# A change to a kernel

A Trainium2 kernel in raw Bass. Each change is traced through the code before it is run; then its result is given, and at the end why.

## The inputs

From the reference program:

~~~python
kernel_name = 'mk_seq_postln_d1_jaxref_r8_d7ed37'
~~~

The reference program's inputs, by name, type and shape:

~~~text
L0_attn_x: float32 [4, 1024, 128]
L0_attn_W_in: float32 [128, 416]
L0_attn_conv_k: float32 [4, 1, 160]
L0_attn_theta: float32 [1, 1, 32, 4, 8]
L0_attn_decay_slopes: float32 [28]
L0_attn_anchor_slopes: float32 [4]
L0_attn_score_scale: float32 [32]
L0_attn_W_re: float32 [4, 4]
L0_attn_W_im: float32 [4, 4]
L0_attn_norm_scale: float32 [8]
L0_attn_W_out: float32 [128, 128]
L0_ffn_router_w: float32 [8, 128]
L0_ffn_w_fc: float32 [8, 512, 128]
L0_ffn_w_proj: float32 [8, 128, 512]
L0_ffn_shared_fc: float32 [512, 128]
L0_ffn_shared_proj: float32 [128, 512]
~~~

## The kernel

This version passes the check below. Parts that the changes do not touch are left out, as marked.

~~~python
from contextlib import ExitStack
import concourse.bass as bass
from concourse import mybir
ALU = mybir.AluOpType
ACT = mybir.ActivationFunctionType
AX = mybir.AxisListType
F32 = mybir.dt.float32
F32R = mybir.dt.float32r
I32 = mybir.dt.int32
U32 = mybir.dt.uint32
P = 128
D = 128
B, L = 4, 1024
TPB = L // P
NT = B * TPB
K, H, M, KQ = 32, 4, 8, 4
REP = K // KQ
KH = K * H
HM = H * M
NF = KH * M
TAPS = 4
HALO = TAPS - 1
E, FF = 8, 512
FC = FF // P
NE = E + 1
GT = 4
BLANK = 4
KG = 64
GK = KH // KG
U = 4
NG = NT // GT
NTOK = B * L
SG = NG // 2
NCONST = 22 + GK * M + KG + TAPS * KH
ROWS = 256
TILES = (2 * NTOK + E * (ROWS - 1)) // ROWS
REGION = NTOK
TABLE = E * REGION + E * ROWS
RW = D + 2
NOWHERE = 1 << 20
ROUND = 12582912.0
TURN = 6.283185
HALF_PI = 1.5707963267948966
EPS = 1e-5
def build(nc, x, x_T, w_mem, w_query, consts, dist, tabs, W_out, router_T, w_up, w_down, out):
    ctx = ExitStack()
    def sb(name, shape, dt=F32):
        return ctx.enter_context(nc.sbuf_tensor(name, shape, dt))
    with ctx:
# ... lines 50 to 56 left out
        table = nc.dram_tensor("table_scratch", (TABLE, RW), F32, kind="Internal").ap()
        pick_dram = nc.dram_tensor("pick_scratch", (2 * NTOK, D), F32, kind="Internal").ap()
# ... lines 59 to 61 left out
def memory(nc, x_T, w_mem, w_query, consts_d, dist_d, tabs, W_out, router_T, x,
           x_tok, y_all, ident, tri, rows, w_out, routerT, table):
    with ExitStack() as c:
        def sb(name, shape, dt=F32):
            return c.enter_context(nc.sbuf_tensor("memory_" + name, shape, dt))
        def ps(name, shape):
            return c.enter_context(nc.psum_tensor("memory_" + name, shape, F32))
        def sem(name):
            return c.enter_context(nc.semaphore("memory_" + name))
        QK = KQ * HM
# ... lines 72 to 156 left out
        HL = L // 2
        FILLS = TABLE // (P * BLANK)
        CHUNKS = ((0, 256), (256, 512), (512, 1024))
# ... lines 160 to 162 left out
        INVERT = {4: 0, 8: 1, 12: 2, 16: 3, 20: 4, 24: 5, 28: 6, 30: 7}
        slope, score, taps_s = consts[:, 0:1], consts[:, 1:2], consts[:, 2:6]
# ... lines 165 to 169 left out
        def _(s):
            s.dma_start(w_in[:], w_mem).then_inc(w_arrived, 16)
            a, e = CHUNKS[0]
            s.dma_start(xT[:, :, HALO + a:HALO + e], x_T[:, :, a:e]).then_inc(x_in[0], 16)
            s.dma_start(dist[:, 0:e], dist_d[:, 0:e]).then_inc(dist_in[0], 16)
            s.dma_start(ident[:], tabs[:, 0:P]).then_inc(tabs_in, 16)
            s.dma_start(tri[:], tabs[:, P:2 * P]).then_inc(tabs_in, 16)
            s.dma_start(wq_raw[:], w_query).then_inc(wq_in, 16)
            for n in range(1, 3):
                a, e = CHUNKS[n]
                s.dma_start(xT[:, :, HALO + a:HALO + e], x_T[:, :, a:e]).then_inc(x_in[n], 16)
            s.dma_start(dist[:, CHUNKS[0][1]:], dist_d[:, CHUNKS[0][1]:]).then_inc(dist_in[1], 16)
            s.dma_start(rows[:], tabs[:, 2 * P:]).then_inc(later_in, 16)
            s.dma_start(w_out[:], W_out).then_inc(later_in, 16)
            s.dma_start(routerT[:], router_T).then_inc(later_in, 16)
            for b in range(B):
                s.wait_ge(ph_done, GT * (b + 1))
                s.dma_start(x_tok[:].rearrange("p (j b) d -> p b j d", b=B)[:, b],
                            x[b].rearrange("(j p) d -> p j d", p=P)).then_inc(later_in, 16)
            s.wait_ge(blanked, 1)
            for n in range(FILLS):
                s.wait_ge(ph_done, min(NT, 17 + n // 5))
                s.dma_start(table[n * P * BLANK:(n + 1) * P * BLANK, :].rearrange("(p r) c -> p r c", p=P), blank[:]
                            ).then_inc(table_set, 16)
            s.wait_ge(later_in, 16 * (B + 3))
            s.wait_ge(table_set, 16 * FILLS)
        @block.scalar
        def _(act):
            act.dma_start(consts[:], consts_d).then_inc(consts_in, 16)
            def keep_z(n):
                act.wait_ge(z_done, n + 1)
                a, e = CHUNKS[n]
                nc.scalar.copy(zs[:, HALO + a:HALO + e], z_at[n]).then_inc(z_kept, 1)
            def exp_p(n):
                act.wait_ge(lp_ready, n + 1)
                a, e = CHUNKS[n]
                nc.scalar.activation(pT[:, a:e], lp[:, a:e], ACT.Exp).then_inc(p_exp, 1)
            def keep_p(n):
                act.wait_ge(p_turned, n + 1)
                a, e = CHUNKS[n]
                nc.scalar.copy(p_tok[:, a // P:e // P].rearrange("p j b k -> p (j b k)"), p_at[n]).then_inc(p_kept, 1)
# ... lines 211 to 218 left out
            def q_part(n):
                act.wait_ge(q_done, n + 1)
                if n >= 2:
                    act.wait_ge(prod_done, 4 * (n - 1))
                nc.scalar.copy(query[:, n % 2], pq[:]).then_inc(q_kept, 1)
            def rounding(i):
                act.wait_ge(ph_done, i + 1)
                if i >= U:
                    act.wait_ge(sum_done, 2 * (i - U) + 2)
                nc.scalar.activation(feat[:, i % U, 0], ph[:], ACT.Copy, bias=ROUND).then_inc(rnd_done, 1)
            def sine(i):
                act.wait_ge(frac_done, i + 1)
                nc.scalar.activation(feat[:, i % U, 1], feat[:, i % U, 0], ACT.Abs).then_inc(abs_done, 1)
                nc.scalar.activation(feat[:, i % U, 0], feat[:, i % U, 0], ACT.Sin, scale=TURN)
            def cosine(i):
                act.wait_ge(abs_done, i + 1)
                nc.scalar.activation(feat[:, i % U, 1], feat[:, i % U, 1], ACT.Sin, scale=-TURN, bias=half_pi[:]
                                     ).then_inc(feat_done, 1)
            def last_row(i, h):
                b = i % B
                act.wait_ge(prod_done, 2 * i + 1 + h)
                if i >= B:
                    act.wait_ge(carried[b], 16 * (i // B))
                nc.scalar.copy(last_rows[96:P, b, h * NF:(h + 1) * NF], nsum[96:P, h * NF:(h + 1) * NF]
                               ).then_inc(rows_kept, 1)
            act.wait_ge(soft_in, 1)
            nc.scalar.activation(sp[:, 1:2], sp[:, 0:1], ACT.Exp).then_inc(soft_exp, 1)
            act.wait_ge(th_made, 1)
            nc.scalar.copy(thst[:, 0], th_f[:]).then_inc(th_high, 1)
# ... lines 248 to 284 left out
        @block.gpsimd
        def _(pool):
            n = [0]
            def link(ins):
                n[0] += 1
                ins.then_inc(pchain, 1)
                pool.wait_ge(pchain, n[0])
            pool.wait_ge(consts_in, 16)
            pool.wait_ge(th_scaled, 1)
            nc.gpsimd.tensor_tensor(th_f[:].rearrange("p g (k m) -> p g k m", m=M),
                                    band.unsqueeze(1).unsqueeze(3).broadcast_to([P, GK, KG, M]),
                                    theta4[:].unsqueeze(2).broadcast_to([P, GK, KG, M]), ALU.mult
                                    ).then_inc(th_made, 1)
            pool.wait_ge(th_high, 1)
            pool.wait_ge(th_made, 1)
            nc.gpsimd.tensor_tensor(thst[:, 1], th_f[:], thst[:, 0].bitcast(F32), ALU.subtract).then_inc(th_low, 1)
            pool.wait_ge(coef_done, 1)
            pool.wait_ge(wq_in, 16)
            def by_h(v):
                return v.unsqueeze(1).unsqueeze(3).broadcast_to([P, KQ, H, M])
            def qhm(v):
                return v.rearrange("p (q h m) -> p q h m", q=KQ, h=H)
            re, im = qhm(wq_raw[:, 0]), qhm(wq_raw[:, 1])
            nc.gpsimd.tensor_tensor(qhm(wq[:, 0]), im, by_h(ncoef[:, 0]), ALU.mult)
            nc.gpsimd.tensor_tensor(qhm(wq_t[:, 0]), re, by_h(ncoef[:, 1]), ALU.mult)
            nc.gpsimd.tensor_tensor(qhm(wq[:, 1]), re, by_h(coef[:, 0]), ALU.mult)
            link(nc.gpsimd.tensor_tensor(qhm(wq_t[:, 1]), im, by_h(ncoef[:, 1]), ALU.mult))
            nc.gpsimd.tensor_tensor(wq[:], wq[:], wq_t[:], ALU.add).then_inc(wq_made, 1)
            def weigh(i):
                j, b = i // B, i % B
                pool.wait_ge(feat_done, i + 1)
                pool.wait_ge(p_kept, 1 if j < 2 else 2 if j < 4 else 3)
                pv = p_tok[:, j, b, :].unsqueeze(2).broadcast_to([P, K, HM])
                for h in range(2):
                    v = feat[:, i % U, h].rearrange("p (k c) -> p k c", k=K)
                    last = nc.gpsimd.tensor_tensor(v, v, pv, ALU.mult)
                last.then_inc(wfeat_done, 1)
            def carry(i):
                b = i % B
                pool.wait_ge(wfeat_done, i + 1)
                pool.wait_ge(rows_kept, 2 * (i - B) + 2)
                nc.gpsimd.sem_inc(carry_due, 1)
                pool.dma_start(feat[0:1, i % U].rearrange("p h c -> p (h c)"), last_rows[P - 1:P, b, :],
                               accum_op=ALU.add).then_inc(carried[b], 16)
            def scale(j):
                pool.wait_ge(red_done, GT * (j + 1))
                pool.wait_ge(inverted, j + 1)
                nc.gpsimd.tensor_tensor(
                    y_all[:, GT * j:GT * j + GT, :].rearrange("p b (k h) -> p b k h", h=H),
                    y_raw[:, j % 2].rearrange("p b (k h) -> p b k h", h=H),
                    inv_den[:, j].unsqueeze(3).broadcast_to([P, B, K, H]), ALU.mult).then_inc(y_done, 1)
            for i in range(NT):
                weigh(i)
                if i >= B:
                    carry(i)
                if i % B == 3 and i > B:
                    scale(i // B - 1)
            scale(TPB - 1)
            pool.wait_ge(y_done, TPB)
        @block.tensor
        def _(pe):
            def scores(n):
                pe.wait_ge(x_in[n], 16)
                a, e = CHUNKS[n]
                for b in range(B):
                    last = nc.tensor.matmul(z_at[n][b * K:(b + 1) * K], w_in[:, KH:KH + K],
                                            xT[:, b, HALO + a:HALO + e], start=True, stop=True)
                last.then_inc(z_done, 1)
# ... lines 353 to 369 left out
            def turn_den(h):
                pe.wait_ge(den_done, h + 1)
                pe.wait_ge(q_kept, 3 * h + 2)
                for t in range(0, HL, P):
                    last = nc.tensor.transpose(pq_v[:, t:t + P], den[:, h * HL + t:h * HL + t + P], ident[:])
                last.then_inc(den_turned, 1)
# ... lines 376 to 449 left out
        def _(dve):
            n = [0]
            def link(ins):
                n[0] += 1
                ins.then_inc(dchain, 1)
                dve.wait_ge(dchain, n[0])
# ... lines 456 to 465 left out
            link(nc.vector.tensor_scalar(sp[:, 2:3], slope, -1.0, None, ALU.mult))
            nc.vector.tensor_tensor(sp[:, 0:1], slope, sp[:, 2:3], ALU.min).then_inc(soft_in, 1)
            nc.vector.tensor_scalar(theta4[:].rearrange("p g m -> p (g m)"), theta_c, 0.15915494309189535, None,
                                    ALU.mult).then_inc(th_scaled, 1)
            link(nc.vector.tensor_tensor(coef[:].rearrange("p i h -> p (i h)"), norm8, diag8, ALU.mult))
            nc.vector.tensor_scalar(ncoef[:], coef[:], -1.0, None, ALU.mult).then_inc(coef_done, 1)
            dve.wait_ge(w_arrived, 16)
            nc.vector.tensor_tensor(wconv[:], taps_row, w_in[:, 0:KH].unsqueeze(1).broadcast_to([P, TAPS, KH]),
# ... lines 474 to 506 left out
            def keep_den(h):
                dve.wait_ge(den_turned, h + 1)
                nc.vector.tensor_scalar(inv_den[:, 4 * h:4 * h + 4].rearrange("p j b k -> p (j b k)"), pq_v, 1e-4,
                                        None, ALU.max).then_inc(den_kept, 1)
            def invert(j):
                dve.wait_ge(den_kept, 1 + j // 4)
                v = inv_den[:, j].rearrange("p b k -> p (b k)")
                nc.vector.reciprocal(v, v).then_inc(inverted, 1)
            def k_part(j):
                dve.wait_ge(k_high, j + 1)
# ... lines 517 to 521 left out
            def fraction(i):
                dve.wait_ge(rnd_done, i + 1)
                v = feat[:, i % U, 0]
                nc.vector.scalar_tensor_tensor(v, v, -ROUND, ph[:], ALU.add, ALU.subtract).then_inc(frac_done, 1)
            def read_out(i):
                j, b = i // B, i % B
# ... lines 528 to 567 left out
def mixture(nc, x_tok, y_all, ident, tri, rows, w_out, routerT, w_up, w_down, table, pick_dram, out):
    with ExitStack() as ctx:
        w1 = ctx.enter_context(nc.sbuf_tensor("w1", [P, NE, FF], F32))
        w2 = ctx.enter_context(nc.sbuf_tensor("w2", [P, NE, FC, D], F32))
        expert = ctx.enter_context(nc.sbuf_tensor("expert", [1, TILES], I32))
        start = ctx.enter_context(nc.sbuf_tensor("start", [1, TILES], I32))
# ... lines 574 to 576 left out
def dispatch(nc, x_tok, y_all, ident, tri, rows, w_out, routerT, w_up, w_down, w1, w2, expert, start, table):
    MOST = REGION // ROWS
    with ExitStack() as c:
        def sb(name, shape, dt=F32):
            return c.enter_context(nc.sbuf_tensor("dispatch_" + name, shape, dt))
        def ps(name, shape):
            return c.enter_context(nc.psum_tensor("dispatch_" + name, shape, F32))
        def sem(name):
            return c.enter_context(nc.semaphore("dispatch_" + name))
        xrow = sb("xrow", [P, 2, NT, RW])
        x1T = sb("x1T", [P, NT, P])
        syT = sb("syT", [P, 2, GT * P])
        res = sb("res", [P, GT, D])
        stats = sb("stats", [P, GT, 6])
        mv = sb("mv", [P, GT, 2])
        lnv = sb("lnv", [P, GT])
        root = sb("root", [P, GT])
        newton = sb("newton", [P, 2, GT])
        rstd = sb("rstd", [P, GT])
        eps = sb("eps", [P, 1])
        ones = sb("ones", [P, P])
        off = sb("off", [P, E])
        lg = sb("lg", [P, GT, E])
        best = sb("best", [P, GT, E])
        which = sb("which", [P, GT, E], U32)
        gap = sb("gap", [P, GT])
        ratio = sb("ratio", [P, GT])
        norm = sb("norm", [P, GT])
        hot = sb("hot", [P, 2, 2, GT, E])
        sel = sb("sel", [P, 2, GT, E])
        part = sb("part", [P, E])
        seen = sb("seen", [P, 2, E])
        base = sb("base", [P, GT, E])
        hit = sb("hit", [P, 2, GT, E])
# ... lines 611 to 624 left out
        pr = ps("pr", [P, GT * E + E])
        sph = [ps(f"sph{i}", [P, GT * P]) for i in range(2)]
        spo = ps("spo", [P, GT * D])
        shared_in = sem("shared_in")
        experts_in = sem("experts_in")
        chain = sem("chain")
        eps_set = sem("eps_set")
        ones_set = sem("ones_set")
        silu_done = sem("silu_done")
        yT_done = sem("yT_done")
        yT_kept = sem("yT_kept")
        proj_done = sem("proj_done")
        var_done = sem("var_done")
        ln_done = sem("ln_done")
        root_done = sem("root_done")
        x1_done = sem("x1_done")
        row_done = sem("row_done")
        xT_done = sem("xT_done")
        xT_kept = sem("xT_kept")
        log_done = sem("log_done")
        log_kept = sem("log_kept")
        gap_done = sem("gap_done")
        ratio_done = sem("ratio_done")
# ... lines 648 to 661 left out
        token = rows[:, P:P + NT]
        def group(g):
            return slice(g * GT, (g + 1) * GT)
        @block.sync
        def _(sp):
            sp.dma_start(w1[:, E], w_up[:, E]).then_inc(shared_in, 16)
            sp.dma_start(w2[:, E], w_down[:, E]).then_inc(shared_in, 16)
            for h in range(2):
                v = slice(h * E // 2, (h + 1) * E // 2)
                sp.dma_start(w1[:, v], w_up[:, v]).then_inc(experts_in, 16)
                sp.dma_start(w2[:, v], w_down[:, v]).then_inc(experts_in, 16)
            sp.wait_ge(shared_in, 32)
            sp.wait_ge(experts_in, 64)
        @block.tensor
        def _(pe):
            def turn_y(g):
                pe.wait_ge(silu_done, g + 1)
                if g:
                    pe.wait_ge(yT_kept, g)
                for t in range(GT):
                    last = nc.tensor.transpose(pa[:, t * P:(t + 1) * P], y_all[:, g * GT + t, :], ident[:])
                last.then_inc(yT_done, 1)
            def project(g):
                pe.wait_ge(yT_kept, g + 1)
                if g:
                    pe.wait_ge(x1_done, g)
                for t in range(GT):
                    last = nc.tensor.matmul(pb[:, t * D:(t + 1) * D], syT[:, g % 2, t * P:(t + 1) * P], w_out[:],
                                            start=True, stop=True)
                last.then_inc(proj_done, 1)
            def turn_x(g):
                pe.wait_ge(x1_done, g + 1)
                if g:
                    pe.wait_ge(xT_kept, g)
                for t in range(GT):
                    last = nc.tensor.transpose(px[:, t * P:(t + 1) * P], xrow[:, 0, g * GT + t, 0:D], ident[:])
                last.then_inc(xT_done, 1)
            def route(g):
                pe.wait_ge(xT_kept, g + 1)
                if g:
                    pe.wait_ge(log_kept, g)
                for t in range(GT):
                    last = nc.tensor.matmul(pl[:, t * E:(t + 1) * E], x1T[:, g * GT + t, :], routerT[:],
                                            start=True, stop=True)
                last.then_inc(log_done, 1)
            def rank(g):
                pe.wait_ge(sel_done, g + 1)
                pe.wait_ge(seen_done, g + 1)
                if g:
                    pe.wait_ge(slot_done, g)
                sv = sel[:, g % 2].rearrange("p t e -> p (t e)")
                nc.tensor.matmul(pr[:, 0:GT * E], tri[:], sv, start=True, stop=False)
                for t in range(GT - 1):
                    nc.tensor.matmul(pr[:, (t + 1) * E:GT * E], ones[:],
                                     sel[:, g % 2, t:t + 1, :].broadcast_to([P, GT - 1 - t, E]), start=False, stop=False)
                nc.tensor.matmul(pr[:, 0:GT * E], ones[:],
                                 seen[:, g % 2].unsqueeze(1).broadcast_to([P, GT, E]), start=False, stop=True
                                 ).then_inc(rank_done, 1)
            def total():
                pe.wait_ge(seen_done, NG + 1)
                nc.tensor.matmul(pr[:, GT * E:], ones[:], seen[:, NG % 2], start=True, stop=True).then_inc(total_done, 1)
            def up(g, q):
                n = g * FC + q
                if n >= 2:
                    pe.wait_ge(rel_done, n - 1)
                if n == 0:
                    pe.wait_ge(shared_in, 32)
                nc.tensor.matmul(sph[q % 2][:], w1[:, E, q * P:(q + 1) * P],
                                 x1T[:, group(g), :].rearrange("p t c -> p (t c)"), start=True, stop=True
                                 ).then_inc(up_done, 1)
            def down(g, t):
                if t == 0:
                    pe.wait_ge(hid_done, g * FC + FC)
                    if g:
                        pe.wait_ge(added, g)
                for q in range(FC):
                    last = nc.tensor.matmul(spo[:, t * D:(t + 1) * D], shid[:, g % 2, q, t * P:(t + 1) * P],
                                            w2[:, E, q, :], start=(q == 0), stop=(q == FC - 1))
                if t == GT - 1:
                    last.then_inc(down_done, 1)
            turn_y(0)
            turn_y(1)
            project(0)
            turn_x(0)
            route(0)
            pe.wait_ge(ones_set, 1)
            rank(0)
            for g in range(NG):
                more = g + 1 < NG
                if more and g:
                    turn_y(g + 1)
                up(g, 0)
                if more:
                    project(g + 1)
                up(g, 1)
                up(g, 2)
                up(g, 3)
                if more:
                    turn_x(g + 1)
                    route(g + 1)
                down(g, 0)
                down(g, 1)
                down(g, 2)
                if more:
                    rank(g + 1)
                else:
                    total()
                down(g, 3)
        @block.scalar
        def _(act):
            def silu(g):
                v = y_all[:, group(g), :]
                nc.scalar.activation(v, v, ACT.Silu).then_inc(silu_done, 1)
            def keep_y(g):
                act.wait_ge(yT_done, g + 1)
                if g >= 2:
                    act.wait_ge(proj_done, g - 1)
                nc.scalar.copy(syT[:, g % 2], pa[:]).then_inc(yT_kept, 1)
            def inverse_root(g):
                act.wait_ge(var_done, g + 1)
                nc.scalar.activation(lnv[:], mv[:, :, 1], ACT.Ln, bias=eps[:]).then_inc(ln_done, 1)
                act.wait_ge(ln_done, g + 1)
                nc.scalar.activation(root[:], lnv[:], ACT.Exp, scale=-0.5).then_inc(root_done, 1)
            def second_row(g):
                act.wait_ge(x1_done, g + 1)
                nc.scalar.copy(xrow[:, 1, group(g), 0:D], xrow[:, 0, group(g), 0:D]).then_inc(row_done, 1)
            def keep_x(g):
                act.wait_ge(xT_done, g + 1)
                nc.scalar.copy(x1T[:, group(g), :].rearrange("p t c -> p (t c)"), px[:]).then_inc(xT_kept, 1)
            def exponential(g):
                act.wait_ge(gap_done, g + 1)
                nc.scalar.activation(ratio[:], gap[:], ACT.Exp).then_inc(ratio_done, 1)
            def relu(g, q):
                n = g * FC + q
                act.wait_ge(up_done, n + 1)
                if n >= 2:
                    act.wait_ge(hid_done, n - 1)
                nc.scalar.activation(srel[:, q % 2, :], sph[q % 2][:], ACT.Relu).then_inc(rel_done, 1)
            def square(g, q):
                act.wait_ge(rel_done, g * FC + q + 1)
                if g >= 2:
                    act.wait_ge(down_done, g - 1)
                nc.scalar.activation(shid[:, g % 2, q, :], srel[:, q % 2, :], ACT.Square).then_inc(hid_done, 1)
            silu(0)
            silu(1)
            keep_y(0)
            for g in range(2, NG):
                silu(g)
            act.wait_ge(eps_set, 1)
            inverse_root(0)
            keep_y(1)
            keep_x(0)
            second_row(0)
            exponential(0)
            for g in range(NG):
                more = g + 1 < NG
                if more and g:
                    keep_y(g + 1)
                for q in range(3):
                    relu(g, q)
                    square(g, q)
                if more:
                    inverse_root(g + 1)
                relu(g, 3)
                square(g, 3)
                if more:
                    keep_x(g + 1)
                    second_row(g + 1)
                    exponential(g + 1)
        @block.gpsimd
        def _(pool):
            for g in range(NG):
                pool.wait_ge(row_done, g + 1)
                pool.wait_ge(weight_done, g + 1)
                pool.wait_ge(slot_done, g + 1)
                for n in range(g * GT, (g + 1) * GT):
                    for r in range(2):
                        nc.gpsimd.indirect_dma_start(
                            out=table, in_=xrow[:, r, n, :], in_offset=None,
                            out_offset=bass.IndirectOffsetOnAxis(ap=slot[:, r, n:n + 1], axis=0)
                        ).then_inc(sent[r], 16)
            for r in range(2):
                pool.wait_ge(sent[r], 16 * NT)
        @block.vector
        def _(dve):
            cnt = [0]
            def link(ins):
                cnt[0] += 1
                ins.then_inc(chain, 1)
                dve.wait_ge(chain, cnt[0])
            nc.vector.memset(eps[:], EPS).then_inc(eps_set, 1)
            nc.vector.memset(seen[:], 0.0).then_inc(seen_done, 1)
            nc.vector.memset(ones[:], 1.0).then_inc(ones_set, 1)
            nc.vector.tensor_scalar(off[:], iota8, float(REGION), -1.0, ALU.mult, ALU.add)
            nc.vector.tensor_scalar(steps[:], rows[:, 0:MOST], float(ROWS), None, ALU.mult)
            nc.vector.memset(tiles[:, 1], 1.0)
            for r in range(2):
                last = nc.vector.tensor_scalar(xrow[:, r, :, D:D + 1].bitcast(U32), token.unsqueeze(2), float(r * NTOK),
                                               None, ALU.add)
            link(last)
            def residual(g):
                dve.wait_ge(proj_done, g + 1)
                link(nc.vector.tensor_tensor(res[:].rearrange("p t c -> p (t c)"), pb[:],
                                             x_tok[:, group(g), :].rearrange("p t c -> p (t c)"), ALU.add))
                for t in range(GT):
                    last = nc.vector.bn_stats(stats[:, t, :], res[:, t, :])
                link(last)
                for t in range(GT):
                    last = nc.vector.bn_aggr(mv[:, t, :], stats[:, t, :])
                last.then_inc(var_done, 1)
            def normalise(g):
                dve.wait_ge(root_done, g + 1)
                link(nc.vector.scalar_tensor_tensor(newton[:, 0], mv[:, :, 1], EPS, root[:], ALU.add, ALU.mult))
                link(nc.vector.scalar_tensor_tensor(newton[:, 1], newton[:, 0], -0.5, root[:], ALU.mult, ALU.mult))
                link(nc.vector.scalar_tensor_tensor(rstd[:], newton[:, 1], 1.5, root[:], ALU.add, ALU.mult))
                for t in range(GT):
                    last = nc.vector.tensor_scalar(xrow[:, 0, g * GT + t, 0:D], res[:, t, :], mv[:, t, 0:1],
                                                   rstd[:, t:t + 1], ALU.subtract, ALU.mult)
                last.then_inc(x1_done, 1)
            def choose(g):
                dve.wait_ge(log_done, g + 1)
                nc.vector.tensor_copy(lg[:].rearrange("p t e -> p (t e)"), pl[:]).then_inc(log_kept, 1)
                dve.wait_ge(log_kept, g + 1)
                for t in range(GT):
                    last = nc.vector.max(best[:, t, :], lg[:, t, :])
                link(last)
                nc.vector.tensor_tensor(gap[:], best[:, :, 1], best[:, :, 0], ALU.subtract).then_inc(gap_done, 1)
                for t in range(GT):
                    last = nc.vector.max_index(which[:, t, :], best[:, t, :], lg[:, t, :])
                link(last)
                hv = hot[:, g % 2]
                link(nc.vector.tensor_tensor(hv, iota8.unsqueeze(1).unsqueeze(1).broadcast_to([P, 2, GT, E]),
                                             which[:, :, 0:2].rearrange("p t r -> p r t").unsqueeze(3)
                                             .broadcast_to([P, 2, GT, E]), ALU.is_equal))
                nc.vector.tensor_tensor(sel[:, g % 2], hv[:, 0], hv[:, 1], ALU.add).then_inc(sel_done, 1)
            def count(g):
                dve.wait_ge(sel_done, g + 1)
                link(nc.vector.tensor_reduce(part[:], sel[:, g % 2].rearrange("p t e -> p e t"), AX.X, ALU.add))
                nc.vector.tensor_tensor(seen[:, (g + 1) % 2], seen[:, g % 2], part[:], ALU.add).then_inc(seen_done, 1)
            def place(g):
                dve.wait_ge(rank_done, g + 1)
                link(nc.vector.tensor_tensor(base[:], pr[:, 0:GT * E].rearrange("p (t e) -> p t e", e=E),
                                             off[:].unsqueeze(1).broadcast_to([P, GT, E]), ALU.add))
                link(nc.vector.tensor_tensor(hit[:], base[:].unsqueeze(1).broadcast_to([P, 2, GT, E]), hot[:, g % 2],
                                             ALU.mult))
                link(nc.vector.tensor_reduce(spot[:], hit[:], AX.X, ALU.add))
                nc.vector.tensor_copy(slot[:, :, group(g)], spot[:]).then_inc(slot_done, 1)
            def weigh(g):
                dve.wait_ge(ratio_done, g + 1)
                link(nc.vector.tensor_scalar(norm[:], ratio[:], 1.0, None, ALU.add))
                link(nc.vector.reciprocal(norm[:], norm[:]))
                nc.vector.tensor_copy(xrow[:, 0, group(g), D + 1], norm[:])
                nc.vector.tensor_tensor(xrow[:, 1, group(g), D + 1], ratio[:], norm[:], ALU.mult
                                        ).then_inc(weight_done, 1)
            def add_shared(g):
                dve.wait_ge(down_done, g + 1)
                nc.vector.tensor_tensor(y_all[:, group(g), :], spo[:].rearrange("p (t c) -> p t c", c=D),
                                        xrow[:, 0, group(g), 0:D], ALU.add).then_inc(added, 1)
            def table_of_tiles():
                dve.wait_ge(total_done, 1)
# ... lines 922 to 932 left out
                link(nc.vector.tensor_tensor(skipped[:], rows[:, 0:TILES], skipped[:], ALU.subtract))
                link(nc.vector.tensor_scalar(skipped[:], skipped[:], float(ROWS), None, ALU.mult))
                link(nc.vector.scalar_tensor_tensor(start[:], owner[0:1, :], float(REGION), skipped[0:1, :], ALU.mult,
                                                    ALU.add))
            residual(0)
            normalise(0)
            choose(0)
            place(0)
            weigh(0)
            count(0)
            for g in range(NG):
                if g + 1 < NG:
                    residual(g + 1)
                    normalise(g + 1)
                    choose(g + 1)
                    place(g + 1)
                    weigh(g + 1)
                    count(g + 1)
                else:
                    table_of_tiles()
                add_shared(g)
def routed(nc, ident, w1, w2, expert, start, table, pick_dram):
    HALVES = ROWS // P
    U = 4
    with ExitStack() as c:
        def sb(name, shape, dt=F32):
            return c.enter_context(nc.sbuf_tensor("routed_" + name, shape, dt))
        def ps(name, shape):
            return c.enter_context(nc.psum_tensor("routed_" + name, shape, F32))
        def sem(name):
            return c.enter_context(nc.semaphore("routed_" + name))
# ... lines 964 to 984 left out
        def tiles(front, body):
            front()
            for t in range(TILES):
                body(t, t % U)
        def beyond(t, n):
            return t + n >= TILES
        def early(t, n):
            return t < n
        def passes(t, u, each):
            return (16 * each // U) * (t - u) + 16 * each
        @block.sync
        def _(sp):
            def load(t, u):
                first = sp.value_load(start[0:1, t:t + 1], min_val=0, max_val=TABLE - ROWS)
                if not early(t, U):
                    sp.wait_ge(scattered[u], passes(t - U, u, HALVES))
                sp.dma_start(xg[:, u], table[bass.ds(first, ROWS), :].rearrange("(h p) c -> p h c", p=P)
                             ).then_inc(loaded[u], 16)
            def front():
                for t in range(U):
                    load(t, t)
            def body(t, u):
                if not beyond(t, U):
                    load(t + U, u)
            tiles(front, body)
            for u in range(U):
                sp.wait_ge(loaded[u], 16 * len(range(u, TILES, U)))
        @block.gpsimd
        def _(pool):
            def body(t, u):
                pool.wait_ge(kept, t + 1)
                for h in range(HALVES):
                    nc.gpsimd.indirect_dma_start(
                        out=pick_dram, in_=ob[:, u, h, :], in_offset=None,
                        out_offset=bass.IndirectOffsetOnAxis(ap=xg[:, u, h, D:D + 1].bitcast(U32), axis=0),
                        bounds_check=2 * NTOK - 1, oob_is_err=False).then_inc(scattered[u], 16)
            tiles(lambda: None, body)
            for u in range(U):
                pool.wait_ge(scattered[u], 16 * HALVES * len(range(u, TILES, U)))
        @block.tensor
        def _(pe):
            def turn(t, u):
                pe.wait_ge(loaded[u], passes(t, u, 1))
                if not early(t, 1):
                    pe.wait_ge(x_kept, t)
                for h in range(HALVES):
                    last = nc.tensor.transpose(px[:, h * P:(h + 1) * P], xg[:, u, h, 0:D], ident[:])
                last.then_inc(turned, 1)
            def up(t, u):
                s = u % 2
                pe.wait_ge(x_kept, t + 1)
                pe.wait_ge(w_ready, t + 1)
                for q in range(FC):
                    if q % 2 == 0 and not early(t, 2):
                        pe.wait_ge(rel_done, 2 * (t - 2) + q // 2 + 1)
                    last = nc.tensor.matmul(ph[s][:, q * ROWS:(q + 1) * ROWS], w1c[:, u, q * P:(q + 1) * P], xs[:, s, :],
                                            start=True, stop=True)
                    if q % 2:
                        last.then_inc(up_done, 1)
            def down(t, u):
                s = u % 2
                pe.wait_ge(hid_done, 2 * t + 2)
                if not early(t, 1):
                    pe.wait_ge(kept, t)
                for h in range(HALVES):
                    for q in range(FC):
                        last = nc.tensor.matmul(po[:, h * D:(h + 1) * D],
                                                hid[:, s, q * ROWS + h * P:q * ROWS + (h + 1) * P],
                                                w2c[:, u, q, :], start=(q == 0), stop=(q == FC - 1))
                last.then_inc(down_done, 1)
            def front():
                turn(0, 0)
                turn(1, 1)
                up(0, 0)
            def body(t, u):
                if not beyond(t, 1):
                    up(t + 1, (u + 1) % U)
                if not beyond(t, 2):
                    turn(t + 2, (u + 2) % U)
                down(t, u)
            tiles(front, body)
        @block.scalar
        def _(act):
            def keep_x(t, u):
                act.wait_ge(turned, t + 1)
                if not early(t, 2):
                    act.wait_ge(up_done, 2 * (t - 2) + 2)
                nc.scalar.copy(xs[:, u % 2, :], px[:]).then_inc(x_kept, 1)
            def rectified(t, u):
                s = u % 2
                for h in range(2):
                    o = h * 2 * ROWS
                    act.wait_ge(up_done, 2 * t + h + 1)
                    if not early(t, 1):
                        act.wait_ge(hid_done, 2 * t + h - 1)
                    nc.scalar.activation(rel[:, h, :], ph[s][:, o:o + 2 * ROWS], ACT.Relu).then_inc(rel_done, 1)
            def squared(t, u):
                s = u % 2
                for h in range(2):
                    o = h * 2 * ROWS
                    act.wait_ge(rel_done, 2 * t + h + 1)
                    if h == 0 and not early(t, 2):
                        act.wait_ge(down_done, t - 1)
                    nc.scalar.activation(hid[:, s, o:o + 2 * ROWS], rel[:, h, :], ACT.Square).then_inc(hid_done, 1)
            def front():
                keep_x(0, 0)
                keep_x(1, 1)
                rectified(0, 0)
                squared(0, 0)
            def body(t, u):
                if not beyond(t, 1):
                    rectified(t + 1, (u + 1) % U)
                if not beyond(t, 2):
                    keep_x(t + 2, (u + 2) % U)
                if not beyond(t, 1):
                    squared(t + 1, (u + 1) % U)
            tiles(front, body)
        @block.vector
        def _(dve):
            def weights(t, u):
                e = dve.value_load(expert[0:1, t:t + 1], min_val=0, max_val=E - 1)
                if not early(t, U):
                    dve.wait_ge(down_done, t - U + 1)
                nc.vector.tensor_copy(w1c[:, u], w1[:, bass.ds(e, 1), :].rearrange("p o f -> p (o f)"))
                nc.vector.tensor_copy(w2c[:, u], w2[:, bass.ds(e, 1)].rearrange("p o c d -> p (o c) d")
                                      ).then_inc(w_ready, 1)
            def front():
                for t in range(3):
                    weights(t, t)
            def body(t, u):
                if not beyond(t, 3):
                    weights(t + 3, (u + 3) % U)
                dve.wait_ge(down_done, t + 1)
                if not early(t, U):
                    dve.wait_ge(scattered[u], passes(t - U, u, HALVES))
                for h in range(HALVES):
                    last = nc.vector.tensor_scalar(ob[:, u, h, :], po[:, h * D:(h + 1) * D], xg[:, u, h, D + 1:D + 2],
                                                   None, ALU.mult)
                last.then_inc(kept, 1)
            tiles(front, body)
def finish(nc, y_all, pick_dram, out):
    with ExitStack() as c:
        def sb(name, shape, dt=F32):
            return c.enter_context(nc.sbuf_tensor("finish_" + name, shape, dt))
        def sem(name):
            return c.enter_context(nc.semaphore("finish_" + name))
# ... lines 1131 to 1134 left out
        mv = sb("mv", [P, 2, GT, 2])
# ... lines 1136 to 1138 left out
        eps = sb("eps", [P, 1])
# ... lines 1140 to 1144 left out
        var_done = sem("var_done")
# ... lines 1146 to 1150 left out
        eps_set = sem("eps_set")
# ... lines 1152 to 1154 left out
        def _(sp):
            def load(g):
                for r in range(2):
                    sp.dma_start(pick[:, r, g * GT:(g + 1) * GT, :],
                                 pick_dram[r * NTOK:(r + 1) * NTOK, :].rearrange("(p t) d -> p t d", p=P)
                                 [:, g * GT:(g + 1) * GT, :]).then_inc(picked[g], 16)
            def store(g):
                s = g % 2
                sp.wait_ge(xo_done, g + 1)
                sp.wait_ge(xo_part, g + 1)
                sp.dma_start(out[:, g * P:(g + 1) * P, :].rearrange("b p d -> p b d"), xo[:, s]).then_inc(stored[s], 16)
            for g in range(NG):
                load(g)
            for g in range(NG):
                store(g)
            for i in range(2):
                sp.wait_ge(stored[i], 16 * NG // 2)
        @block.gpsimd
        def _(pool):
            for g in range(NG):
                pool.wait_ge(picked[g], 32)
                if g >= 2:
                    pool.wait_ge(res_done, g - 1)
                nc.gpsimd.tensor_tensor(both[:, g % 2], pick[:, 0, g * GT:(g + 1) * GT, :],
                                        pick[:, 1, g * GT:(g + 1) * GT, :], ALU.add).then_inc(both_done, 1)
        @block.scalar
        def _(act):
            act.wait_ge(eps_set, 1)
            for g in range(NG):
                s = g % 2
                act.wait_ge(var_done, g + 1)
                nc.scalar.activation(std[:, s], mv[:, s, :, 1], ACT.Sqrt, bias=eps[:]).then_inc(std_done, 1)
                act.wait_ge(shift_done, g + 1)
                if g >= 2:
                    act.wait_ge(stored[s], 8 * (g - s))
                for t in range(GT - 1):
                    last = nc.scalar.activation(xo[:, s, t, :], res[:, s, t, :], ACT.Identity,
                                                bias=shift[:, s, t:t + 1], scale=rstd[:, s, t:t + 1])
                last.then_inc(xo_done, 1)
        @block.vector
        def _(dve):
            nc.vector.memset(eps[:], EPS).then_inc(eps_set, 1)
            def add(g):
                s = g % 2
                dve.wait_ge(both_done, g + 1)
                if g >= 2:
                    dve.wait_ge(xo_done, g - 1)
                    dve.wait_ge(xo_part, g - 1)
                nc.vector.tensor_tensor(res[:, s], both[:, s], y_all[:, g * GT:(g + 1) * GT, :], ALU.add
                                        ).then_inc(res_done, 1)
            def measure(g):
                s = g % 2
                dve.wait_ge(res_done, g + 1)
                for t in range(GT):
                    last = nc.vector.bn_stats(stats[:, s, t, :], res[:, s, t, :])
                last.then_inc(stats_done, 1)
                dve.wait_ge(stats_done, g + 1)
                for t in range(GT):
                    last = nc.vector.bn_aggr(mv[:, s, t, :], stats[:, s, t, :])
                last.then_inc(var_done, 1)
            def invert(g):
                s = g % 2
                dve.wait_ge(std_done, g + 1)
                nc.vector.reciprocal(rstd[:, s], std[:, s]).then_inc(rstd_done, 1)
                dve.wait_ge(rstd_done, g + 1)
                nc.vector.scalar_tensor_tensor(shift[:, s], mv[:, s, :, 0], -1.0, rstd[:, s], ALU.mult, ALU.mult
                                               ).then_inc(shift_done, 1)
                if g >= 2:
                    dve.wait_ge(stored[s], 8 * (g - s))
                t = GT - 1
                nc.vector.tensor_scalar(xo[:, s, t, :], res[:, s, t, :], mv[:, s, t, 0:1], rstd[:, s, t:t + 1],
                                        ALU.subtract, ALU.mult).then_inc(xo_part, 1)
            add(0)
            measure(0)
            for g in range(NG):
                if g + 1 < NG:
                    add(g + 1)
                invert(g)
                if g + 1 < NG:
                    measure(g + 1)
def kernel(**inputs):
# ... lines 1236 to 1240 left out
    def flat(name):
        return np.asarray(inputs["L0_attn_" + name], np.float32)
    def ffn(name):
        return np.asarray(inputs["L0_ffn_" + name], np.float32)
    x, W_in, conv = flat("x"), flat("W_in"), flat("conv_k")[:, 0]
    consts = np.zeros((P, NCONST), np.float32)
    consts[:, 0] = np.tile(np.concatenate([flat("decay_slopes"), flat("anchor_slopes")]), B)
    consts[:, 1] = np.tile(flat("score_scale"), B)
    consts[:, 2:6] = np.tile(conv[:, KH:KH + K].T, (B, 1))
# ... lines 1250 to 1252 left out
    consts[:, 22:38] = np.tile(flat("theta").reshape(GK, KG, M).transpose(1, 0, 2).reshape(KG, GK * M), (2, 1))
    consts[:, 38:102] = np.tile(np.eye(KG), (2, 1))
# ... lines 1255 to 1262 left out
    down = np.concatenate([ffn("w_proj"), ffn("shared_proj")[None]])
# ... lines 1264 to 1277 left out
    args = [nc.dram_tensor(n, a.shape, mb.dt.float32, kind="ExternalInput").ap() for n, a in arrays.items()]
    out = nc.dram_tensor("out", (B, L, D), mb.dt.float32, kind="ExternalOutput").ap()
# ... lines 1280 to 1283 left out
~~~

## The check

Each version is built for the chip and then run in the instruction-level simulator with its race detector on. The run must end, and the outputs must be finite and agree with the reference within bounds. A version can fail by a data race, a semaphore race, a deadlock, NaN or inf, wrong values, a read of memory that it has not written, or a refusal by the build. The simulator fills memory that was never written with NaN and refuses most reads of bytes that still belong to an earlier tile. The race detector takes semaphore waits and drains, with what follows from them, as order. Queue order serves between TensorE's matmuls and transposes, except in the row-tile case below; on another engine it does not order a compute instruction's write after an earlier compute instruction's read, whatever the distance. It also counts as data races, when nothing orders them, two engines on one PSUM bank and 32-partition quadrant, reads included; two matmuls from different row tiles of one tiling mode into one bank and quadrant; and two Pool instructions in which different Q7 cores both read or both write the same 16 partitions, the cores being counted from each operand's start partition. A wait on an engine's compute instruction covers its earlier compute instructions. Most reads of SBUF or PSUM bytes last written under another tensor's name are refused, padding included.

## Change 1, to the kernel above

~~~diff
--- before.py
+++ after.py
@@ -589,11 +589,9 @@
         res = sb("res", [P, GT, D])
         stats = sb("stats", [P, GT, 6])
         mv = sb("mv", [P, GT, 2])
-        lnv = sb("lnv", [P, GT])
         root = sb("root", [P, GT])
         newton = sb("newton", [P, 2, GT])
         rstd = sb("rstd", [P, GT])
-        eps = sb("eps", [P, 1])
         ones = sb("ones", [P, P])
         off = sb("off", [P, E])
         lg = sb("lg", [P, GT, E])
@@ -601,7 +599,6 @@
         which = sb("which", [P, GT, E], U32)
         gap = sb("gap", [P, GT])
         ratio = sb("ratio", [P, GT])
-        norm = sb("norm", [P, GT])
         hot = sb("hot", [P, 2, 2, GT, E])
         sel = sb("sel", [P, 2, GT, E])
         part = sb("part", [P, E])
@@ -628,14 +625,12 @@
         shared_in = sem("shared_in")
         experts_in = sem("experts_in")
         chain = sem("chain")
-        eps_set = sem("eps_set")
         ones_set = sem("ones_set")
         silu_done = sem("silu_done")
         yT_done = sem("yT_done")
         yT_kept = sem("yT_kept")
         proj_done = sem("proj_done")
         var_done = sem("var_done")
-        ln_done = sem("ln_done")
         root_done = sem("root_done")
         x1_done = sem("x1_done")
         row_done = sem("row_done")
@@ -684,7 +679,7 @@
             def project(g):
                 pe.wait_ge(yT_kept, g + 1)
                 if g:
-                    pe.wait_ge(x1_done, g)
+                    pe.wait_ge(var_done, g)
                 for t in range(GT):
                     last = nc.tensor.matmul(pb[:, t * D:(t + 1) * D], syT[:, g % 2, t * P:(t + 1) * P], w_out[:],
                                             start=True, stop=True)
@@ -742,31 +737,30 @@
             turn_y(0)
             turn_y(1)
             project(0)
+            project(1)
             turn_x(0)
             route(0)
             pe.wait_ge(ones_set, 1)
             rank(0)
             for g in range(NG):
-                more = g + 1 < NG
-                if more and g:
-                    turn_y(g + 1)
+                if g + 2 < NG:
+                    turn_y(g + 2)
+                if g + 1 < NG:
+                    turn_x(g + 1)
                 up(g, 0)
-                if more:
-                    project(g + 1)
+                if g + 2 < NG:
+                    project(g + 2)
+                if g + 1 < NG:
+                    route(g + 1)
                 up(g, 1)
                 up(g, 2)
                 up(g, 3)
-                if more:
-                    turn_x(g + 1)
-                    route(g + 1)
-                down(g, 0)
-                down(g, 1)
-                down(g, 2)
-                if more:
+                if g + 1 < NG:
                     rank(g + 1)
                 else:
                     total()
-                down(g, 3)
+                for t in range(GT):
+                    down(g, t)
         @block.scalar
         def _(act):
             def silu(g):
@@ -777,20 +771,15 @@
                 if g >= 2:
                     act.wait_ge(proj_done, g - 1)
                 nc.scalar.copy(syT[:, g % 2], pa[:]).then_inc(yT_kept, 1)
-            def inverse_root(g):
-                act.wait_ge(var_done, g + 1)
-                nc.scalar.activation(lnv[:], mv[:, :, 1], ACT.Ln, bias=eps[:]).then_inc(ln_done, 1)
-                act.wait_ge(ln_done, g + 1)
-                nc.scalar.activation(root[:], lnv[:], ACT.Exp, scale=-0.5).then_inc(root_done, 1)
             def second_row(g):
                 act.wait_ge(x1_done, g + 1)
                 nc.scalar.copy(xrow[:, 1, group(g), 0:D], xrow[:, 0, group(g), 0:D]).then_inc(row_done, 1)
             def keep_x(g):
                 act.wait_ge(xT_done, g + 1)
                 nc.scalar.copy(x1T[:, group(g), :].rearrange("p t c -> p (t c)"), px[:]).then_inc(xT_kept, 1)
-            def exponential(g):
+            def slope(g):
                 act.wait_ge(gap_done, g + 1)
-                nc.scalar.activation(ratio[:], gap[:], ACT.Exp).then_inc(ratio_done, 1)
+                nc.scalar.activation(ratio[:], gap[:], ACT.Tanh, scale=0.5).then_inc(ratio_done, 1)
             def relu(g, q):
                 n = g * FC + q
                 act.wait_ge(up_done, n + 1)
@@ -805,36 +794,44 @@
             silu(0)
             silu(1)
             keep_y(0)
+            keep_y(1)
             for g in range(2, NG):
                 silu(g)
-            act.wait_ge(eps_set, 1)
-            inverse_root(0)
-            keep_y(1)
             keep_x(0)
             second_row(0)
-            exponential(0)
+            slope(0)
+            second_row(1)
             for g in range(NG):
-                more = g + 1 < NG
-                if more and g:
-                    keep_y(g + 1)
-                for q in range(3):
-                    relu(g, q)
-                    square(g, q)
-                if more:
-                    inverse_root(g + 1)
+                if g + 2 < NG:
+                    keep_y(g + 2)
+                if g + 1 < NG:
+                    keep_x(g + 1)
+                relu(g, 0)
+                square(g, 0)
+                relu(g, 1)
+                square(g, 1)
+                if g + 1 < NG:
+                    slope(g + 1)
+                relu(g, 2)
+                square(g, 2)
                 relu(g, 3)
                 square(g, 3)
-                if more:
-                    keep_x(g + 1)
-                    second_row(g + 1)
-                    exponential(g + 1)
+                if g + 2 < NG:
+                    second_row(g + 2)
         @block.gpsimd
         def _(pool):
+            def inverse_root(g):
+                pool.wait_ge(var_done, g + 1)
+                nc.gpsimd.tensor_scalar(root[:], mv[:, :, 1], EPS, -0.5, ALU.add, ALU.pow).then_inc(root_done, 1)
+            inverse_root(0)
+            inverse_root(1)
             for g in range(NG):
                 pool.wait_ge(row_done, g + 1)
                 pool.wait_ge(weight_done, g + 1)
                 pool.wait_ge(slot_done, g + 1)
                 for n in range(g * GT, (g + 1) * GT):
+                    if n == g * GT + 2 and g + 2 < NG:
+                        inverse_root(g + 2)
                     for r in range(2):
                         nc.gpsimd.indirect_dma_start(
                             out=table, in_=xrow[:, r, n, :], in_offset=None,
@@ -849,7 +846,6 @@
                 cnt[0] += 1
                 ins.then_inc(chain, 1)
                 dve.wait_ge(chain, cnt[0])
-            nc.vector.memset(eps[:], EPS).then_inc(eps_set, 1)
             nc.vector.memset(seen[:], 0.0).then_inc(seen_done, 1)
             nc.vector.memset(ones[:], 1.0).then_inc(ones_set, 1)
             nc.vector.tensor_scalar(off[:], iota8, float(REGION), -1.0, ALU.mult, ALU.add)
@@ -885,7 +881,7 @@
                 for t in range(GT):
                     last = nc.vector.max(best[:, t, :], lg[:, t, :])
                 link(last)
-                nc.vector.tensor_tensor(gap[:], best[:, :, 1], best[:, :, 0], ALU.subtract).then_inc(gap_done, 1)
+                nc.vector.tensor_tensor(gap[:], best[:, :, 0], best[:, :, 1], ALU.subtract).then_inc(gap_done, 1)
                 for t in range(GT):
                     last = nc.vector.max_index(which[:, t, :], best[:, t, :], lg[:, t, :])
                 link(last)
@@ -908,10 +904,8 @@
                 nc.vector.tensor_copy(slot[:, :, group(g)], spot[:]).then_inc(slot_done, 1)
             def weigh(g):
                 dve.wait_ge(ratio_done, g + 1)
-                link(nc.vector.tensor_scalar(norm[:], ratio[:], 1.0, None, ALU.add))
-                link(nc.vector.reciprocal(norm[:], norm[:]))
-                nc.vector.tensor_copy(xrow[:, 0, group(g), D + 1], norm[:])
-                nc.vector.tensor_tensor(xrow[:, 1, group(g), D + 1], ratio[:], norm[:], ALU.mult
+                nc.vector.tensor_scalar(xrow[:, 0, group(g), D + 1], ratio[:], 0.5, 0.5, ALU.mult, ALU.add)
+                nc.vector.tensor_scalar(xrow[:, 1, group(g), D + 1], ratio[:], -0.5, 0.5, ALU.mult, ALU.add
                                         ).then_inc(weight_done, 1)
             def add_shared(g):
                 dve.wait_ge(down_done, g + 1)
@@ -936,15 +930,20 @@
                                                     ALU.add))
             residual(0)
             normalise(0)
+            residual(1)
             choose(0)
+            normalise(1)
             place(0)
             weigh(0)
             count(0)
             for g in range(NG):
+                if g + 2 < NG:
+                    residual(g + 2)
                 if g + 1 < NG:
-                    residual(g + 1)
-                    normalise(g + 1)
                     choose(g + 1)
+                if g + 2 < NG:
+                    normalise(g + 2)
+                if g + 1 < NG:
                     place(g + 1)
                     weigh(g + 1)
                     count(g + 1)
~~~

### Trace

1. Hunks in order.
 - Allocations: lnv, eps, norm, eps_set and ln_done are removed.
 - project(g) waits on var_done instead of x1_done (bank pb).
 - PE order: project(1) moves up front; turn_y/project run two groups ahead, and turn_x, route, rank and down are regrouped (pa, pb, px, pl, pr, sph, spo).
 - ScalarE: inverse_root goes; exponential becomes slope (Tanh, scale 0.5, into ratio); keep_y(1) and second_row(1) move up; the loop order changes.
 - Pool: inverse_root(g) writes root from mv[:, :, 1] by add and pow, incrementing root_done.
 - VectorE: eps memset removed, gap operands swapped, weigh written from tanh, residual two groups ahead (res, stats, mv).

2. Removed names. In dispatch, eps was read only by the removed Ln, lnv only by the removed Exp, norm only in weigh. finish opens its own `eps` and `eps_set`. No printed reader remains.

3. pb under project. project(1) waits `pe.wait_ge(var_done, g)`, so var_done >= 1, after `pe.wait_ge(yT_kept, 2)`. The reader of pb is residual(0)'s tensor_tensor, which is linked before bn_stats and bn_aggr, and bn_aggr increments var_done. The read is therefore finished when project(1) writes. The same holds for project(2) with var_done >= 2, and for project(NG-1) = project(7) with var_done >= 7. NG is 32/4 = 8. pb is safe.

4. What else did the old x1_done wait carry? In the old project(1), x1_done >= 1 meant that normalise(0) had finished, so proj_done >= 2 implied that res had been read. The new project(1) needs only var_done >= 1 and yT_kept >= 2. Question: does anything now order the writes of res after its last readers? res is one buffer, `res = sb("res", [P, GT, D])`.

5. VectorE prologue. It is `residual(0)`, `normalise(0)`, `residual(1)`.
 - normalise(0) ends with four `nc.vector.tensor_scalar(xrow[:, 0, g * GT + t, 0:D], res[:, t, :], mv[:, t, 0:1], rstd...)`, the last followed by `last.then_inc(x1_done, 1)`. They are not linked. The preceding link waits cover only the three newton steps.
 - residual(1) starts with `dve.wait_ge(proj_done, 2)` and then writes all of res in its tensor_tensor. Its link comes after that write.
 - proj_done = 2 comes from project(1), whose sources are yT_kept >= 2 (keep_y(1) on ScalarE, after yT_done 2 and silu) and var_done >= 1 (the end of residual(0)). turn_x(0), the first PE instruction to wait on x1_done, is issued after project(1). No chain from x1_done reaches proj_done 2.
 So the write of res[:, 0:4, :] follows four earlier VectorE reads of the same bytes with queue order alone. The check says that queue order on an engine other than TensorE does not order a write after an earlier read. The Trainium skill's Vector engine page likewise says that the DRAIN is not a data-visibility fence. This is a data race at group 1.

6. The other VectorE writes in residual(1). stats and mv are written after the link on its tensor_tensor. A wait on an engine's compute instruction covers its earlier compute instructions, so the normalise(0) reads of mv are done. Only res is exposed.

7. The same place in later trips. In loop trip g, residual(g+2) follows normalise(g+1). For g = 0, normalise(1) is followed by place(0) and count(0), which contain links whose waits cover normalise(1)'s reads before residual(2). For g = 3, normalise(4) in trip 2 is followed by place(3) and count(3) before residual(5). For g = 5, residual(7) is the last; place(5) and count(5) stand between. Only residual(1) lacks the fence.

8. root and Pool. inverse_root(1) writes root after var_done >= 2; that increment comes from residual(1)'s bn_aggr, behind links that follow normalise(0), so root's readers are finished. For g+2, residual(g+2) again lies after normalise(g+1). mv is rewritten only after normalise has waited root_done, which Pool raises after reading mv. The operands are SBUF, so the ban on PSUM for GpSimd is not touched. Each Q7 core works on its own partitions with both operands starting at partition 0. The Trainium skill does not say whether pow is accepted on Pool, so a small doubt about the build remains.

9. Values. gap is best0 - best1, and tanh(gap/2) gives 0.5 + 0.5·tanh = sigmoid(gap), the old 1/(1+exp(-gap)); the second weight is 0.5 - 0.5·tanh, matching ratio·norm. gap is rewritten in choose(g+1) after weigh(g) waited ratio_done. ratio is rewritten by slope(g+1) after gap_done g+2, which follows weigh(g) through count(g)'s link. The two xrow column writes touch different bytes, and weight_done on the second covers the first.

10. Deadlock, first trips.
 - route(0) needs keep_x(0), which stands before slope(0); choose(0) then gives gap_done 1 and log_done is met; normalise(1) gets root_done 2 from Pool, so x1_done 2 frees second_row(1) and turn_x(1).
 - turn_y(2) needs yT_kept 2, already done by the early keep_y(1). project(2) needs yT_kept 3 from keep_y(2), which waits yT_done 3 and proj_done 1. No cycle.
 - Pool's inverse_root(2) needs row_done 1, weight_done 1 and slot_done 1, then var_done 3 from residual(2), which waits proj_done 3. All come earlier.
 - slope(1) follows square(0,1) and waits gap_done 2, from choose(1) after route(1) and keep_x(1), which precedes relu(0,0). rank(1) follows up(0,3), which needs only rel_done 2. Middle trips repeat this.
 - Last trip g = 7: no lookahead runs, total() waits seen_done 9, supplied by the memset and eight counts. It ends.

11. PSUM after reordering. turn_x(1) waits xT_kept 1, route(1) log_kept 1, rank(1) slot_done 1, up(0,2) rel_done 1, down(1,0) added 1. Each waits for its bank's reader. The split of tokens over syT still has proj_done g-1 before reuse of its slot.

12. Weighing. The unordered write of res by residual(1) against normalise(0)'s four reads is visible on every schedule, since no semaphore chain joins x1_done 1 to proj_done 2. The pow operation on Pool is the only other doubt, and nothing shown refuses it. The forecast is a data race on res.

Verdict before the run: it fails with a data race (chance of passing: 4 in 100).

### Result

The version was refused by the build.

~~~text
AssertionError: tensor_scalar on nc.gpsimd: op0=add and op1=pow must each be one of bypass, add, subtract, mult, max, min, is_equal, is_gt, is_ge, is_le, is_lt, the Pool engine's TENSOR_SCALAR op set (neuron-cc: NCC_IXCG966 "Instruction engine check failed (Pool)"; a bit-vector op pair is a Vector-engine-only form there, NCC_IBIR766). not_equal and the bit-vector ops run on nc.vector.tensor_scalar; divide, pow, mod and abs_max on neither engine's tensor_scalar
  line 574, in mixture: dispatch(nc, x_tok, y_all, ident, tri, rows, w_out, routerT, w_up, w_down, w1, w2, expert, start, table)
  line 821, in dispatch: @block.gpsimd
  line 826, in _: inverse_root(0)
  line 825, in inverse_root: nc.gpsimd.tensor_scalar(root[:], mv[:, :, 1], EPS, -0.5, ALU.add, ALU.pow).then_inc(root_done, 1)
~~~

## Trying a fix

The message refuses `tensor_scalar` on Pool at `inverse_root(0)`, line 825: op1 `pow` is outside Pool's set, and neither engine's `tensor_scalar` takes it. Change 1 set this off when it moved the inverse root there; step 8 left only a doubt. The repair tried here is an inverse square root built from mult, add and casts. A seed from half the exponent bits, within about 3.5 percent, takes two Newton steps on Pool and the existing third in `normalise`. Each dependent Pool instruction needs a completion wait. Restoring Ln and Exp would undo the aim of the change. No other printed line uses `pow`. The build stopped before the race of step 5: `residual(1)` overwrites `res` while `normalise(0)` may still be reading it. `residual(g)` therefore has to wait for `x1_done` g.

~~~diff
--- before.py
+++ after.py
@@ -591,4 +591,5 @@
         mv = sb("mv", [P, GT, 2])
         root = sb("root", [P, GT])
+        guess = sb("guess", [P, 2, GT])
         newton = sb("newton", [P, 2, GT])
         rstd = sb("rstd", [P, GT])
@@ -633,4 +634,5 @@
         var_done = sem("var_done")
         root_done = sem("root_done")
+        root_chain = sem("root_chain")
         x1_done = sem("x1_done")
         row_done = sem("row_done")
@@ -821,7 +823,23 @@
         @block.gpsimd
         def _(pool):
+            made = [0]
+            def link(ins):
+                made[0] += 1
+                ins.then_inc(root_chain, 1)
+                pool.wait_ge(root_chain, made[0])
             def inverse_root(g):
                 pool.wait_ge(var_done, g + 1)
-                nc.gpsimd.tensor_scalar(root[:], mv[:, :, 1], EPS, -0.5, ALU.add, ALU.pow).then_inc(root_done, 1)
+                v, a = guess[:, 0], guess[:, 1]
+                link(nc.gpsimd.tensor_scalar(v, mv[:, :, 1], EPS, None, ALU.add))
+                link(nc.gpsimd.tensor_scalar(a, v.bitcast(U32), -0.5, 1597463007.0, ALU.mult, ALU.add))
+                link(nc.gpsimd.tensor_scalar(root[:].bitcast(U32), a, 1.0, None, ALU.mult))
+                for step in range(2):
+                    link(nc.gpsimd.tensor_tensor(a, root[:], root[:], ALU.mult))
+                    link(nc.gpsimd.tensor_tensor(a, a, v, ALU.mult))
+                    link(nc.gpsimd.tensor_scalar(a, a, -0.5, 1.5, ALU.mult, ALU.add))
+                    last = nc.gpsimd.tensor_tensor(root[:], root[:], a, ALU.mult)
+                    if step == 0:
+                        link(last)
+                last.then_inc(root_done, 1)
             inverse_root(0)
             inverse_root(1)
@@ -858,4 +876,6 @@
             def residual(g):
                 dve.wait_ge(proj_done, g + 1)
+                if g:
+                    dve.wait_ge(x1_done, g)
                 link(nc.vector.tensor_tensor(res[:].rearrange("p t c -> p (t c)"), pb[:],
                                              x_tok[:, group(g), :].rearrange("p t c -> p (t c)"), ALU.add))
~~~

Every Pool operation is now mult or add, and the chain waits order each scratch read and write. Two steps bring the seed to about 5e-6 and the third to float32 accuracy. The `x1_done` wait covers all reads of `res` and counts only earlier VectorE work, so it adds no cycle. The scratch takes 32 bytes where 36 were removed. The main risk is Pool's treatment of uint32 operands beside float immediates; a race elsewhere in the new order is less likely. Chance of passing: 77 in 100.

The patched version passed the check.

The run confirms that the builder and the simulator accept the Pool seed from uint32 bits and that the values stay within bounds; it was not run on a chip. The `pow` fault is cured, at the price of one Pool instruction becoming eleven. "`residual(g)` therefore has to wait" holds only for g = 1 (step 7). The `x1_done` wait was not tested alone; a completion wait ending `normalise(0)` would also serve.

## Why change 1 failed

The builder checks each op of a Pool `tensor_scalar` against a fixed set and refuses the instruction while the program is still being built. The rule comes from the message. Before the change these lines were protected because the inverse root ran on ScalarE as Ln and Exp, and VectorE ran `normalise(0)`, whose reads end in `x1_done`, before the PE could issue `project(1)`.

On a chip. The build refuses this version, so no program exists and nothing reaches a chip.

The trace in hindsight. Step 8 went wrong. It reached the new Pool instruction, noted "a small doubt about the build", and moved on; step 12 then set the doubt aside because "nothing shown refuses it". Acceptance was assumed from silence. The printed line showed `ALU.pow` in a `tensor_scalar` on an engine whose other printed compute instructions use only mult, add and subtract, all in `tensor_tensor`. A build refusal also comes before any race, so that doubt had to be ranked first.

The `res` race of step 5 stands in the printed code: nothing joins `x1_done` 1 to the write in `residual(1)`. No run showed it, and the patched version closes it with `dve.wait_ge(x1_done, g)`.

Step 10's "It ends" was not run for the failing version. The patched version, which keeps the order of the change and adds waits, did end.

To carry over. When a change moves arithmetic to another engine, check each op of the new instruction against the op set which that engine's instruction form accepts, as with pow in a Pool `tensor_scalar`. A refusal by the build is met before any race.
